# A change to a kernel

A Trainium2 kernel in raw Bass. Each change is traced through the code before it is run; then its result is given, and at the end why.

## The inputs

From the reference program:

~~~python
kernel_name = 'mk_audio_tower_d1_tok_aud1d256_r4_f6013a'
~~~

The reference program's inputs, by name, type and shape:

~~~text
x: float32 [16, 4000]
L0_attn_Wq: float32 [64, 512]
L0_attn_Wk: float32 [64, 512]
L0_attn_Wv: float32 [64, 512]
L0_attn_Wo: float32 [512, 64]
L0_ffn_sW1: float32 [64, 64]
L0_ffn_sb1: float32 [64]
L0_ffn_sW2: float32 [64, 128]
L0_ffn_sb2: float32 [128]
L0_ffn_sW3: float32 [128, 64]
L0_ffn_sb3: float32 [64]
L0_ffn_eW1: float32 [4, 64, 128]
L0_ffn_eb1: float32 [4, 128]
L0_ffn_eW2: float32 [4, 128, 64]
L0_ffn_eb2: float32 [4, 64]
L0_ffn_eW3: float32 [4, 64, 64]
L0_ffn_eb3: float32 [4, 64]
L0_ffn_gW: float32 [64, 4]
L0_ffn_gb: float32 [4]
~~~

## The kernel

This version passes the check below. Parts that the changes do not touch are left out, as marked.

~~~python
from contextlib import ExitStack
import numpy as np
import concourse.bass as bass
from concourse import mybir
ALU = mybir.AluOpType
ACT = mybir.ActivationFunctionType
F32 = mybir.dt.float32
F16 = mybir.dt.float16
I32 = mybir.dt.int32
AX_X = mybir.AxisListType.X
NB, NS = 16, 4000
UP, WIN = 4, 64
HOP = WIN // UP
# ... lines 14 to 19 stand in the diff
NG = NB // 2
TB = 2 * P
TG = 2 * TB
# ... lines 23 to 29 stand in the diff
    at, out = 0, {}
    for name, n in sizes:
        out[name] = (at, at + n)
        at += n
    return out, at
CF, NCF = columns([("interp", 128), ("ident", 128), ("dft", 128), ("fold4", 128), ("minus_low", 1)])
CH, NCH = columns([("ident", 128), ("spread", 4 * 128)])
WA, NWA = columns([("q", H * F), ("k", H * F), ("v", H * F), ("o", H * F)])
WF, NWF = columns([("w1", E * 128 + F), ("gate", E), ("w2", E * F), ("w2s", 2 * 128), ("w3", 3 * F),
                   ("b1", E + 1), ("b2", 3), ("gb", E), ("b3", 2 * F)])
NV = 4 * E + 2
KV = 72
def constants():
    a = -0.75
    cf = np.zeros((128, NCF), np.float32)
    cf[:, slice(*CF["ident"])] = np.eye(128)
    for c in range(2):
        for i in range(HOP):
            for j in range(UP):
                for k in range(4):
                    t = abs(j / UP - (k - 1))
                    w = ((a + 2) * t - (a + 3)) * t * t + 1 if t <= 1 else ((a * t - 5 * a) * t + 8 * a) * t - 4 * a
                    cf[c * HOP + i + k, CF["interp"][0] + c * WIN + UP * i + j] += w
    n = np.arange(WIN)
# ... lines 54 to 62 stand in the diff
            cf[k, at + k] += 1
            cf[R, at + k] -= 2 if k else 1
            if k:
                cf[F - k, at + k] += 1
    for c in range(2):
        for v in range(2, 4):
            cf[c * NV + v * E:c * NV + v * E + E, CF["minus_low"][0]] = -1
        cf[c * NV + 4 * E + 1, CF["minus_low"][0]] = -1
    ch = np.zeros((128, NCH), np.float16)
    ch[:, slice(*CH["ident"])] = np.eye(128)
    for pair in range(2):
        for c in range(2):
            for v in range(2):
                for e in range(2):
                    at = CH["spread"][0] + (2 * pair + c) * 128 + e * F
                    ch[c * NV + v * E + 2 * pair + e, at:at + F] = 1
    return cf, ch
def build(nc, x, cf_in, ch_in, wa_in, wf_in, out, y_dram):
    with ExitStack() as ctx:
        def sb(name, shape, dt=F32):
            return ctx.enter_context(nc.sbuf_tensor(name, shape, dt))
        def sem(name):
            return ctx.enter_context(nc.semaphore(name))
        cf = sb("cf", [128, NCF])
        ch = sb("ch", [128, NCH], F16)
        wa = sb("wa", [F, NWA])
        wf = sb("wf", [128, NWF])
        area = sb("area", [128, 3 * NB * P + 2 * NB * F])
        tapsT = area[:, 0:NB * P]
        poly = area[:, NB * P:2 * NB * P]
        gauss = area[:, 2 * NB * P:3 * NB * P]
# ... lines 94 to 112 stand in the diff
        outW = sb("outW", [128, 2, F])
        XT = sb("XT", [128, 3, TG], F16)
        YP = sb("YP", [128, 2, 2, 2, TG], F16)
        YS = sb("YS", [128, 3, H, TG], F16)
        probs = sb("probs", [P, 3, 4, TB])
        ZS = sb("ZS", [128, 2, 2, TG])
        AO = sb("AO", [128, TB])
        h2 = sb("h2", [P, NB * 2, F])
# ... lines 121 to 133 left out
        w16 = sb("w16", [P, NB, KV], F16)
        WT = sb("WT", [KV, NB, P], F16)
# ... lines 136 to 138 left out
        ps = ctx.enter_context(nc.psum_tensor("ps", [128, 8, 512], F32))
        def half_bank(n, rows, tiles):
            return ps[0:rows, n, :].bitcast(F16)[:, 0:tiles * 128].rearrange("p (t n) -> p t n", t=tiles)
        ident = cf[:, slice(*CF["ident"])]
# ... lines 143 to 156 stand in the diff
        xt_mm, xt_cp, y_mm, y_hi, y_lo = (sem(s) for s in ("xt_mm", "xt_cp", "y_mm", "y_hi", "y_lo"))
        y_out = [[sem(f"y_out{i}_{k}") for k in range(2)] for i in range(2)]
        y_in = [[sem(f"y_in{i}_{k}") for k in range(2)] for i in range(3)]
        yd_mm, yd_hi, yd_lo = (sem(s) for s in ("yd_mm", "yd_hi", "yd_lo"))
        s_mm, s_act, z_mm, z_cp = (sem(s) for s in ("s_mm", "s_act", "z_mm", "z_cp"))
        ao_mm, ao_cp, ta_mm, h2_done = (sem(s) for s in ("ao_mm", "ao_cp", "ta_mm", "h2_done"))
        mirrored, packed = sem("mirrored"), sem("packed")
        ln_dve, ln_pool, x2s_done, x2t_mm, x2t_cp = (sem(s) for s in ("ln_dve", "ln_pool", "x2s_done", "x2t_mm", "x2t_cp"))
        w1_split, gate_mm, gate_dve, gate_act, b3_hi = (
            sem(s) for s in ("w1_split", "gate_mm", "gate_dve", "gate_act", "b3_hi"))
        route_done, wt_mm, wt_cp = (sem(s) for s in ("route_done", "wt_mm", "wt_cp"))
        l1_mm, l1_act, l1_dve, l2_mm, l2_act = (sem(s) for s in ("l1_mm", "l1_act", "l1_dve", "l2_mm", "l2_act"))
        wb_mm, mix_done, l3_mm, fo_cp, to_mm, res_done = (
            sem(s) for s in ("wb_mm", "mix_done", "l3_mm", "fo_cp", "to_mm", "res_done"))
# ... lines 171 to 186 stand in the diff
                    stage_read(sp, g - 3, k)
                sp.wait_ge(y_lo, 2 * g + k - 1)
                sp.dma_start(y_dram[g % 3][:, :, k, :], YP[:, g % 2, :, k, :]).then_inc(y_out[g % 2][k], 16)
            def read_back(g, k):
                sp.wait_ge(y_out[g % 2][k], 16 * ((g + 1) // 2))
                if g >= 3:
                    sp.wait_ge(s_mm, 8 * (g - 3) + 4 * (k + 1))
                stage = y_dram[g % 3]
                for hl in range(2):
                    for copy in range(2):
                        row = 64 * hl + R * copy
                        src = bass.AP(stage.tensor, stage.offset + (2 * hl + k) * TG,
                                      [[4 * TG, R], [R * 4 * TG, 4], [1, TG]])
                        sp.dma_start(YS[row:row + R, g % 3, 4 * k:4 * k + 4, :], src).then_inc(y_in[g % 3][k], 16)
# ... lines 201 to 205 left out
            for g in range(NG):
                sp.wait_ge(res_done, g + 1)
                sp.dma_start(out[2 * g:2 * g + 2, 0:NW - 1, :].rearrange("b (p c) f -> p b (c f)", c=2),
                             res[0:P - 1, g % 2].rearrange("p b c f -> p b (c f)")).then_inc(out_done[g % 2], 16)
                sp.dma_start(out[2 * g:2 * g + 2, NW - 1, :].rearrange("(a b) f -> a b f", a=1),
                             res[P - 1:P, g % 2, :, 0, :]).then_inc(out_done[g % 2], 16)
            for k in range(2):
                sp.wait_ge(out_done[k], 32 * (NG // 2))
        @block.tensor
        def _(pe):
            mm = nc.tensor.matmul
            def keep_warm(count):
                for _ in range(count):
# ... lines 219 to 236 stand in the diff
                           start=True, stop=True)
# ... lines 238 to 262 stand in the diff
                    pe.wait_ge(const16_in, 16)
                else:
                    pe.wait_ge(xs_pool, g)
                if g >= 1:
                    pe.wait_ge(xt_cp, g)
                if g >= 4:
# ... lines 269 to 275 stand in the diff
                                                ident16[0:P, 0:P])
                t.then_inc(xt_mm, 1)
            def y_project(g, k):
# ... lines 279 to 285 stand in the diff
                    last = mm(ps[R * i:R * i + R, 6, 0:TG], scoreP[:, k, i, :], XT[:, g % 3, :],
                              start=True, stop=True)
                last.then_inc(y_mm, 1)
# ... lines 289 to 299 stand in the diff
                g, t = divmod(n, 8)
                (bb, half), cj = unit_of[t // 2], t % 2
# ... lines 302 to 305 left out
                for j in range(2):
                    if g == 0:
                        pe.wait_ge(yd_lo, 4 * half + 2 * j + 2)
                    for c in range(4):
                        k0, k1 = R * c, min(R * c + R, P)
                        last = mm(ps[k0:k1, 2 * (n % 2) + j, 0:TG].rearrange("p (h n) -> p h n", h=2),
# ... lines 312 to 314 left out
                last.then_inc(s_mm, 1)
            def mix(n):
# ... lines 317 to 319 left out
                keys = P - cj
                pe.wait_ge(s_act, n + 1)
# ... lines 322 to 328 stand in the diff
                              start=(cj == 0), stop=(cj == 1))
                last.then_inc(z_mm, 1)
            def attn_out(g):
                pe.wait_ge(z_cp, 4 * g + 4)
                for half in range(2):
                    for c in range(2):
                        for o in range(2):
                            at = F * c + R * o
                            z = ZS[:, g % 2, half, :].rearrange("p (b c n) -> p b c n", b=2, c=2)[:, :, c, :]
                            last = mm(ps[at:at + R, 7, 0:TB].rearrange("p (b n) -> p b n", b=2),
                                      outW[:, half, R * o:R * o + R], z, start=(half == 0), stop=(half == 1))
                last.then_inc(ao_mm, 1)
            def attn_out_T(g):
                pe.wait_ge(ao_cp, g + 1)
                for bb in range(2):
                    for c in range(4):
                        q0, q1 = R * c, min(R * c + R, P)
                        last = mm(ps[q0:q1, 7, bb * 128:(bb + 1) * 128], AO[:, bb * P + q0:bb * P + q1], ident,
                                  start=True, stop=True)
                last.then_inc(ta_mm, 1)
            def x2_transpose(g):
# ... lines 350 to 353 left out
                xt = half_bank(7, 128, 4)
                for i in range(4):
                    for c in range(4):
                        last = nc.tensor.transpose(xt[R * c:R * c + R, i, 0:P], x2s[:, g % 2, i, R * c:R * c + R],
                                                   ident16[0:P, 0:P])
                last.then_inc(x2t_mm, 1)
            def gates(r):
                bank = 6 + r
# ... lines 362 to 365 left out
                for i in range(NB):
                    row = NB * r + i
                    last = mm(ps[0:P, bank, 2 * i * E:2 * (i + 1) * E],
                              X2T[:, row // 4, (row % 4) * P:(row % 4 + 1) * P],
                              wg[:].rearrange("p k e -> p (k e)"), start=True, stop=True)
                last.then_inc(gate_mm, 1)
            def routing_T(r):
                pe.wait_ge(route_done, r + 1)
                pe.wait_ge(w16_set, 1)
                wt = half_bank(6 + r, KV, 8)
                for b in range(8):
# ... lines 377 to 397 stand in the diff
                    y_project(2, n - 7)
                if t == (3 if g == 1 else 0) and 1 <= g < NG - 2:
                    x_transpose(g + 2)
                if t == (4 if g == 1 else 1) and 1 <= g < NG - 2:
                    y_project(g + 2, 0)
                if t == (5 if g == 1 else 3) and 1 <= g < NG - 2:
                    y_project(g + 2, 1)
                if t == (4 if g == 1 else 2) and g >= 1:
                    if g + 2 < NG:
                        pe.wait_ge(xt_cp, g + 3)
# ... lines 408 to 418 left out
            def layer1(g, e):
# ... lines 420 to 426 left out
                for k, w in enumerate((w1h, w1l)):
                    for c in range(2):
                        if e < E:
                            last = mm(ps[F * c:F * c + F, n % 3, 0:TG], w[:, e * 128 + F * c:e * 128 + F * c + F],
                                      X2T[:, g, :], start=(k == 0), stop=(k == 1))
                        else:
                            last = mm(ps[F * c:F * c + F, n % 3, 0:TB].rearrange("p (b n) -> p b n", b=2),
# ... lines 434 to 437 left out
            def layer2(g, k):
# ... lines 439 to 441 left out
                if k < 2:
# ... lines 443 to 445 left out
                    for j in range(2):
                        e = 2 * k + j
                        last = mm(ps[F * j:F * j + F, 3 + n % 2, 0:TG],
                                  wf[:, WF["w2"][0] + e * F:WF["w2"][0] + (e + 1) * F], H1[:, g % 2, e, :],
                                  start=True, stop=True)
                else:
                    pe.wait_ge(l1_dve, 2 * g + 2)
                    for c in range(2):
                        for m in range(2):
                            at = WF["w2s"][0] + c * 128 + F * m
                            o = ps[F * m:F * m + F, 3 + n % 2, 0:TG].rearrange("p (b c n) -> p b c n", b=2, c=2)
                            last = mm(o[:, :, c, :], wf[:, at:at + F],
# ... lines 458 to 460 left out
            def spread(g, k):
# ... lines 462 to 466 left out
                for c in range(2):
                    for e in range(2):
                        at = CH["spread"][0] + (2 * k + c) * 128 + F * e
                        o = ps[F * e:F * e + F, 5, 0:TG].rearrange("p (b c n) -> p b c n", b=2, c=2)[:, :, c, :]
                        last = mm(o, ch[0:KV, at:at + F], WT[:, 2 * g:2 * g + 2, :], start=True, stop=True)
# ... lines 472 to 487 left out
            def result_T(g):
                pe.wait_ge(fo_cp, g + 1)
                for bb in range(2):
                    for c in range(2):
                        q0, q1 = F * c, min(F * c + F, P)
                        last = mm(ps[q0:q1, OUT_BANK[g], bb * 128:(bb + 1) * 128],
# ... lines 494 to 547 left out
        dve1_at = {}
        gate_at = {}
        class Steps:
            def __init__(self, eng, s):
                self.eng, self.s, self.n = eng, s, 0
            def done(self, ins):
                ins.then_inc(self.s, 1)
                self.n += 1
                return self.n
            def wait(self, n=None):
                self.eng.wait_ge(self.s, self.n if n is None else n)
        @block.vector
# ... lines 560 to 612 stand in the diff
                st.wait(st.done(v.tensor_reduce(norm[:, 0, rows], of[:, rows, 0:NBIN], AX_X, ALU.add)))
                st.done(v.scalar_tensor_tensor(norm[:, 2, rows], norm[:, 0, rows], 2.0, norm[:, 1, rows],
                                               ALU.mult, ALU.subtract))
# ... lines 616 to 660 stand in the diff
                if g >= 3:
                    dve.wait_ge(y_out[g % 2][k], 16 * ((g - 1) // 2))
                if g >= 2:
                    v.tensor_copy(YP[:, g % 2, 0, k, :], ps[:, 6, 0:TG]).then_inc(y_hi, 1)
                dve.wait_ge(y_hi, m + 1)
                v.tensor_tensor(YP[:, g % 2, 1, k, :], ps[:, 6, 0:TG], YP[:, g % 2, 0, k, :],
                                ALU.subtract).then_inc(y_lo, 1)
# ... lines 668 to 679 left out
            def add_attention(g):
# ... lines 681 to 683 left out
                v.scalar_tensor_tensor(h2[:, rows, :], ps[0:P, 7, 0:4 * F].rearrange("p (t f) -> p t f", f=F), 0.0,
                                       tok[:, rows, :], ALU.max, ALU.add).then_inc(h2_done, 1)
# ... lines 686 to 741 left out
            def gate_gap(r):
                gst.wait()
# ... lines 744 to 749 left out
            def gate_rows(r):
# ... lines 751 to 759 left out
                gst.done(v.tensor_tensor(wv[:, :, :, E:2 * E], weight, wv[:, :, :, 0:E], ALU.subtract))
                v.tensor_tensor(wv[:, :, :, 3 * E:4 * E], weight, wv[:, :, :, 0:E], ALU.subtract).then_inc(route_done, 1)
            def routing_take(r):
                dve.wait_ge(wt_mm, r + 1)
                v.tensor_copy(WT[:, 8 * r:8 * r + 8, :], half_bank(6 + r, KV, 8)[:, :, 0:P]).then_inc(wt_cp, 1)
            def head_low(h):
                dve.wait_ge(yd_hi, h + 1)
# ... lines 767 to 789 stand in the diff
            centre(later)
            z_take(0, 1)
            dve.wait_ge(square_done, 1)
            total(later, masked)
            variance(later)
            z_take(0, 2)
            x_take(2)
            y_take(2, 0)
# ... lines 798 to 905 left out
                if g == 3:
                    routing_take(1)
# ... lines 908 to 980 stand in the diff
                fn(gt[:, 2], gt[:, 0], ACT.Sigmoid, scale=-1.0).then_inc(gate_act, 1)
            def gap_sigmoids(r):
                act.wait_ge(gate_dve, gate_at["gap", r])
                fn(gs[:, 5], gs[:, 4], ACT.Sigmoid).then_inc(gate_act, 1)
                fn(gs[:, 6], gs[:, 4], ACT.Sigmoid, scale=-1.0).then_inc(gate_act, 1)
            for n in range(8 * NG):
                act.wait_ge(s_mm, n + 1)
                if n >= 3:
                    act.wait_ge(z_mm, n - 2)
# ... lines 990 to 1003 stand in the diff
                    gap_sigmoids(0)
            def relu1(g, e):
# ... lines 1006 to 1009 left out
                fn(H1[:, g % 2, e, :], ps[:, n % 3, 0:TG], ACT.Relu,
                   bias=wf[:, WF["b1"][0] + e:WF["b1"][0] + e + 1]).then_inc(l1_act, 1)
            def relu2(g, k):
# ... lines 1013 to 1016 left out
                dst = H2r[:, g % 2, k, :] if k < 2 else H2[:, g % 2, 2, :]
                fn(dst, ps[:, 3 + n % 2, 0:TG], ACT.Relu,
                   bias=wf[:, WF["b2"][0] + k:WF["b2"][0] + k + 1]).then_inc(l2_act, 1)
# ... lines 1020 to 1031 left out
        def _(pool):
            v = nc.gpsimd
            v.memset(warm[:], 0.0).then_inc(warm_set, 1)
# ... lines 1035 to 1051 stand in the diff
                v.tensor_tensor(norm[:, 4, rows], norm[:, 3, rows], half_neg[0:P, rows],
                                ALU.pow).then_inc(rstd_done, 1)
            def split_rows(g):
                rows = slice(4 * g, 4 * g + 4)
                pool.wait_ge(rstd_done, min(g + 1, 5))
                v.tensor_tensor(xn[:, rows, :], mag[:, rows, 0:R],
                                norm[:, 4, rows].unsqueeze(2).broadcast_to([P, 4, R]), ALU.mult).then_inc(xn_pool, 1)
                high, low, twice = parts(rows)
# ... lines 1060 to 1062 left out
                v.tensor_tensor(low, twice, high, ALU.subtract).then_inc(xs_pool, 1)
            def norm2(g):
                pool.wait_ge(ln_dve, 3 * g + 2)
                v.tensor_tensor(lnsq[:], ln[:], ln[:], ALU.mult).then_inc(ln_pool, 1)
                pool.wait_ge(ln_dve, 3 * g + 3)
                v.tensor_scalar(lnst[:, 3, :], lnst[:, 2, :], 1.0 / F, EPS, ALU.mult, ALU.add).then_inc(ln_pool, 1)
# ... lines 1069 to 1071 left out
                v.tensor_tensor(x2[:], ln[:], lnst[:, 4, :].unsqueeze(2).broadcast_to([P, 4, F]),
                                ALU.mult).then_inc(ln_pool, 1)
                pool.wait_ge(ln_pool, 5 * g + 4)
                if g >= 2:
                    pool.wait_ge(x2t_mm, g - 1)
                v.tensor_copy(x2s[:, g % 2, :, 0:F], x2[:]).then_inc(ln_pool, 1)
# ... lines 1078 to 1089 stand in the diff
            pool.wait_ge(w1_split, 1)
            v.tensor_tensor(w1l[:], wf[:, 0:E * 128 + F + E], w1h[:], ALU.subtract).then_inc(w1_split, 1)
            b3 = wf[0:KV, slice(*WF["b3"])]
            v.tensor_copy(b3h[:], b3).then_inc(b3_hi, 1)
            pool.wait_ge(b3_hi, 1)
            v.tensor_scalar(b3h[:], b3h[:], cf[0:KV, slice(*CF["minus_low"])], None, ALU.mult).then_inc(b3_hi, 1)
            pool.wait_ge(b3_hi, 2)
            v.tensor_tensor(b3s[:], b3h[:], b3, ALU.add).then_inc(w1_split, 1)
# ... lines 1098 to 1106 left out
            for rows in (slice(0, 12), later):
                pool.wait_ge(dve1, dve1_at["token", later.start if rows == later else third.start])
                v.tensor_copy(tok[:, rows, NBIN:F], tok[:, rows, NBIN - 2:0:-1]).then_inc(mirrored, 1)
# ... lines 1110 to 1114 left out
def stacked(*blocks):
    return np.concatenate([a for a, n in blocks for _ in range(n)], axis=0)
def kernel(**inputs):
    import concourse.bacc as bacc
    from concourse.bass_utils import run_bass_kernel_spmd
    a = {k: np.asarray(v) for k, v in inputs.items()}
# ... lines 1121 to 1127 stand in the diff
        wf[rows:rows + block.shape[0], c0:c0 + block.shape[1]] = block
    for half in range(2):
# ... lines 1130 to 1144 left out
    put("gb", 0, 0, np.broadcast_to(ffn["gb"][None, :], (128, E)))
    last_bias = stacked((ffn["eb3"], 4), (ffn["sb3"][None, :], 2))
    for c in range(2):
# ... lines 1148 to 1155 stand in the diff
    out = nc.dram_tensor("tower_out", (NB, NW, F), F32, kind="ExternalOutput").ap()
    y_stage = [nc.dram_tensor(f"y_stage{i}", (128, 2, 2, TG), F16, kind="Internal").ap() for i in range(3)]
    build(nc, *aps, out, y_stage)
    r = run_bass_kernel_spmd(nc, [arrays], core_ids=[0])
    return r.results[0]["tower_out"]
~~~

## The check

Each version is built for the chip and then run in the instruction-level simulator with its race detector on. The run must end, and the outputs must be finite and agree with the reference within bounds. A version can fail by a data race, a semaphore race, a deadlock, NaN or inf, wrong values, a read of memory that it has not written, or a refusal by the build. The simulator fills memory that was never written with NaN and refuses most reads of bytes that still belong to an earlier tile.

## Change 1, to the kernel above

~~~diff
--- before.py
+++ after.py
@@ -14,6 +14,7 @@
 NW = (UP * (NS - 1) + 1 - WIN) // WIN + 1
 P = (NW + 1) // 2
 TAP = 2 * HOP + 3
+TAPS = 36
 NBIN = WIN // 2 + 1
 F, H, E = WIN, 8, 4
 R = F // 2
@@ -23,7 +24,7 @@
 QSCALE = 64.0
 SCORE_SCALE = float(F) ** 0.5 / QSCALE
 ALPHA, BETA = 0.12, 0.9
-HEAD_BANK = (2, 3, 5, 6, 4, 7, 5, 4)
+HEAD_BANK = (2, 3, 4, 5, 7, 4, 5, 7)
 EPS = 1e-5
 OUT_BANK = (NG - 1) * (6,) + (7,)
 def columns(sizes):
@@ -54,9 +55,9 @@
     for c in range(2):
         at = CF["dft"][0] + c * WIN
         for k in range(NBIN):
-            cf[c * WIN + n, at + k] = np.cos(2 * np.pi * n * k / WIN)
+            cf[c * WIN + n, at + k] = 0.5 * np.cos(2 * np.pi * n * k / WIN)
         for k in range(1, NBIN - 1):
-            cf[c * WIN + n, at + NBIN + k - 1] = np.sin(2 * np.pi * n * k / WIN)
+            cf[c * WIN + n, at + NBIN + k - 1] = 0.5 * np.sin(2 * np.pi * n * k / WIN)
     for r in range(4):
         at = CF["fold4"][0] + r * R
         for k in range(R):
@@ -94,19 +95,19 @@
         spec2 = area[0:P, 3 * NB * P:].rearrange("p (t f) -> p t f", f=F)
         H1 = area[:, 0:2 * (E + 1) * TG].rearrange("p (s e n) -> p s e n", s=2, e=E + 1)
         H2 = area[:, 2 * (E + 1) * TG:2 * (E + 4) * TG].rearrange("p (s k n) -> p s k n", s=2, k=3)
-        mag = sb("mag", [P, NB * 2, NBIN])
+        square7 = sb("square7", [128, NB * P])
+        mag = sb("mag", [P, NB * 2, NBIN + 1])
         masked = sb("masked", [P, NB * 2, NBIN])
         dist = sb("dist", [P, NB * 2, NBIN])
         tok = sb("tok", [P, NB * 2, F])
-        stat = sb("stat", [P, 2, NB * 2])
         norm = sb("norm", [P, 8, NB * 2])
         xn = sb("xn", [P, NB * 2, R])
         xs = sb("xs", [P, NB * 2, 4 * R], F16)
         half_neg = sb("half_neg", [128, 2 * NB])
         warm = sb("warm", [128, 128], F16)
-        idle = sb("idle", [1, 1])
-        wqT = sb("wqT", [F, H, 128])
-        wkT = sb("wkT", [F, H, R])
+        idle = sb("idle", [1, 5])
+        wqT = sb("wqT", [128, H // 2, 128])
+        wkT = sb("wkT", [128, H // 2, R])
         wvT = sb("wvT", [F, H, R])
         scoreW = sb("scoreW", [128, H, 4, R], F16)
         scoreP = sb("scoreP", [128, 2, 4, R], F16)
@@ -143,14 +144,14 @@
         ident16 = ch[:, slice(*CH["ident"])]
         interp_in, const_in, const16_in, attn_w_in, ffn_w_in = (
             sem(s) for s in ("interp_in", "const_in", "const16_in", "attn_w_in", "ffn_w_in"))
-        taps_in = [sem(f"taps_in{q}") for q in range(4)]
+        taps_in = [sem(f"taps_in{q}") for q in range(2)]
         w16_set = sem("w16_set")
-        warm_set, idle_set, pad_set, interp_mm, gsq_done, gauss_done, poly_dve, poly_act, sum_pool, sum_dve = (
-            sem(s) for s in ("warm_set", "idle_set", "pad_set", "interp_mm", "gsq_done", "gauss_done", "poly_dve",
-                             "poly_act", "sum_pool", "sum_dve"))
-        level_pool, over_pool, masked_pool = (sem(s) for s in ("level_pool", "over_pool", "masked_pool"))
+        warm_set, idle_set, interp_mm, gsq_done, gauss_done, poly_done, sum_done = (
+            sem(s) for s in ("warm_set", "idle_set", "interp_mm", "gsq_done", "gauss_done", "poly_done", "sum_done"))
         dft_mm, sq_done, act1, dve1 = (sem(s) for s in ("dft_mm", "sq_done", "act1", "dve1"))
-        wfold_mm, wfold_cp, wprod_mm, wprod_cp = (sem(s) for s in ("wfold_mm", "wfold_cp", "wprod_mm", "wprod_cp"))
+        wfold_mm, vfold_mm, wq_cp, wk_cp, wv_cp, wprod_mm, wprod_hi, wprod_lo, wout_mm, wout_cp = (
+            sem(s) for s in ("wfold_mm", "vfold_mm", "wq_cp", "wk_cp", "wv_cp", "wprod_mm", "wprod_hi", "wprod_lo",
+                             "wout_mm", "wout_cp"))
         xn_pool = sem("xn_pool")
         xs0_done, xs_pool, half_set, square_done, rstd_done = (
             sem(s) for s in ("xs0_done", "xs_pool", "half_set", "square_done", "rstd_done"))
@@ -171,16 +172,14 @@
         out_done = [sem("out_done0"), sem("out_done1")]
         block = ctx.enter_context(nc.Block())
         first, others, third, later = slice(0, 8), slice(8, 2 * NB), slice(8, 12), slice(12, 2 * NB)
-        middle, last = slice(8, 20), slice(20, 2 * NB)
+        second, rest = slice(8, 16), slice(16, 2 * NB)
         unit_of = [(bb, half) for half in range(2) for bb in range(2)]
         def stage_read(eng, g, k):
             eng.wait_ge(y_in[g % 3][k], 64 * ((g - 1) // 3 + 1))
         @block.sync
         def _(sp):
-            for q in range(4):
-                cols = slice(4 * q * P, 4 * (q + 1) * P)
-                sp.wait_ge(pad_set, q + 1)
-                sp.dma_start(tapsT[0:TAP, cols], x[:, cols]).then_inc(taps_in[q], 16)
+            for i, cols in enumerate((slice(0, 4 * P), slice(4 * P, NB * P))):
+                sp.dma_start(tapsT[0:TAPS, cols], x[:, cols]).then_inc(taps_in[i], 16)
             sp.dma_start(wf[:], wf_in).then_inc(ffn_w_in, 16)
             def send(g, k):
                 if g >= 4:
@@ -219,18 +218,16 @@
                     mm(ps[:, 0, :].rearrange("p (a n) -> p a n", a=4), warm[:],
                        warm[:].unsqueeze(1).broadcast_to([128, 4, 128]), start=True, stop=True)
             pe.wait_ge(warm_set, 1)
-            keep_warm(8)
+            keep_warm(5)
             pe.wait_ge(interp_in, 16)
             for q in range(4):
-                pe.wait_ge(taps_in[q], 16)
-                mm(ps[:, 4 + q, 0:4 * P], cf[:, slice(*CF["interp"])], tapsT[:, 4 * q * P:4 * (q + 1) * P],
+                if q < 2:
+                    pe.wait_ge(taps_in[q], 16)
+                mm(ps[:, 4 + q, 0:4 * P], cf[0:TAPS, slice(*CF["interp"])], tapsT[0:TAPS, 4 * q * P:4 * (q + 1) * P],
                    start=True, stop=True).then_inc(interp_mm, 1)
             pe.wait_ge(const_in, 16)
             for q in range(4):
-                if q < 2:
-                    pe.wait_ge(sum_pool, q + 1)
-                else:
-                    pe.wait_ge(sum_dve, q - 1)
+                pe.wait_ge(sum_done, q + 1)
                 for i in range(4):
                     b = 4 * q + i
                     t = mm(ps[0:P, q, i * 128:(i + 1) * 128], poly[:, b * P:(b + 1) * P], cf[:, slice(*CF["dft"])],
@@ -238,25 +235,33 @@
                 t.then_inc(dft_mm, 1)
             pe.wait_ge(attn_w_in, 16)
             fold4 = cf[0:F, slice(*CF["fold4"])]
+            for p in range(H // 2):
+                mm(ps[:, 4, p * 128:(p + 1) * 128], wa[:, WA["q"][0] + p * 128:WA["q"][0] + (p + 1) * 128], fold4,
+                   start=True, stop=True)
+            for p in range(H // 2):
+                t = mm(ps[:, 5, p * R:(p + 1) * R], wa[:, WA["k"][0] + p * 128:WA["k"][0] + (p + 1) * 128],
+                       fold4[:, 0:R], start=True, stop=True)
+            t.then_inc(wfold_mm, 1)
+            pe.wait_ge(sq_done, 4)
             for h in range(H):
-                mm(ps[0:F, 4 + h // 4, (h % 4) * 128:(h % 4 + 1) * 128],
-                   wa[:, WA["q"][0] + h:WA["q"][1]:H], fold4, start=True, stop=True)
+                t = mm(ps[0:F, 3, h * R:(h + 1) * R], wa[:, WA["v"][0] + h * F:WA["v"][0] + (h + 1) * F],
+                       fold4[:, 0:R], start=True, stop=True)
+            t.then_inc(vfold_mm, 1)
+            pe.wait_ge(wq_cp, 1)
+            pe.wait_ge(wk_cp, 1)
             for h in range(H):
-                mm(ps[0:F, 6, h * R:(h + 1) * R], wa[:, WA["k"][0] + h:WA["k"][1]:H], fold4[:, 0:R],
-                   start=True, stop=True)
-            for h in range(H):
-                t = mm(ps[0:F, 7, h * R:(h + 1) * R], wa[:, WA["v"][0] + h:WA["v"][1]:H], fold4[:, 0:R],
+                k0 = F * (h % 2)
+                t = mm(ps[:, 6 + h % 2, (h // 2) * 128:(h // 2 + 1) * 128].rearrange("p (r f) -> p r f", r=4),
+                       wqT[k0:k0 + F, h // 2, :], wkT[k0:k0 + F, h // 2, :].unsqueeze(1).broadcast_to([F, 4, R]),
                        start=True, stop=True)
-            t.then_inc(wfold_mm, 1)
-            pe.wait_ge(wfold_cp, 3)
-            for h in range(H):
-                mm(ps[:, 4 + h // 4, (h % 4) * 128:(h % 4 + 1) * 128].rearrange("p (r f) -> p r f", r=4), wqT[:, h, :],
-                   wkT[:, h, :].unsqueeze(1).broadcast_to([F, 4, R]), start=True, stop=True)
+            t.then_inc(wprod_mm, 1)
+            pe.wait_ge(wv_cp, 1)
             for h in range(H):
                 at = R * (h % 4)
-                t = mm(ps[at:at + R, 6, (h // 4) * F:(h // 4 + 1) * F], wvT[:, h, :],
+                t = mm(ps[at:at + R, 2, (h // 4) * F:(h // 4 + 1) * F], wvT[:, h, :],
                        wa[:, WA["o"][0] + h * F:WA["o"][0] + (h + 1) * F], start=True, stop=True)
-            t.then_inc(wprod_mm, 1)
+            t.then_inc(wout_mm, 1)
+            keep_warm(8)
             def x_transpose(g):
                 if g == 0:
                     pe.wait_ge(xs0_done, 1)
@@ -269,7 +274,7 @@
                     pe.wait_ge(h2_done, g - 3)
                 if g >= 5:
                     pe.wait_ge(x2t_cp, g - 4)
-                xt = half_bank(7, 128, 4)
+                xt = half_bank(7 if g else 1, 128, 4)
                 for i in range(4):
                     for c in range(4):
                         t = nc.tensor.transpose(xt[R * c:R * c + R, i, 0:P], xs[:, 4 * g + i, R * c:R * c + R],
@@ -279,7 +284,6 @@
                 pe.wait_ge(xt_cp, g + 1)
                 if g == 1 and k == 0:
                     pe.wait_ge(packed, 1)
-                    pe.wait_ge(yd_lo, 4)
                 else:
                     pe.wait_ge(y_lo, 2 * g + k - 2)
                 for i in range(4):
@@ -289,11 +293,12 @@
             def y_direct(h):
                 if h == 0:
                     pe.wait_ge(xt_cp, 1)
-                    pe.wait_ge(wprod_cp, 4)
-                if h == 5:
+                    pe.wait_ge(wprod_lo, 2)
+                    pe.wait_ge(wout_cp, 1)
+                if h == 4:
                     pe.wait_ge(xt_cp, 2)
-                if h >= 6:
-                    pe.wait_ge(yd_lo, 3 if h == 6 else 5)
+                if h >= 5:
+                    pe.wait_ge(yd_lo, h - 2)
                 mm(ps[:, HEAD_BANK[h], 0:TG], scoreW[:, h].rearrange("p r f -> p (r f)"), XT[:, 0, :],
                    start=True, stop=True).then_inc(yd_mm, 1)
             def scores(n):
@@ -322,7 +327,9 @@
                 if cj == 0 and 4 * g + u >= 2:
                     pe.wait_ge(z_cp, 4 * g + u - 1)
                 if n == 0:
-                    pe.wait_ge(yd_lo, H)
+                    pe.wait_ge(yd_lo, 6)
+                if n == 2:
+                    pe.wait_ge(yd_lo, 7)
                 for hh in range(4):
                     last = mm(ps[R * hh:R * hh + R, 4 + bb, half * TB:(half + 1) * TB],
                               xn[0:keys, 4 * g + 2 * bb + cj, :], probs[0:keys, n % 3, hh, :],
@@ -377,21 +384,20 @@
                     last = nc.tensor.transpose(wt[:, b, 0:P], w16[:, 8 * r + b, :], ident16[0:P, 0:P])
                 last.then_inc(wt_mm, 1)
             x_transpose(0)
-            for h in range(5):
+            for h in range(4):
                 y_direct(h)
             x_transpose(1)
+            y_project(1, 0)
             for n in range(8 * NG):
                 g, t = divmod(n, 8)
                 scores(n)
                 if n >= 2:
                     mix(n - 2)
                 if n == 0:
-                    y_direct(5)
-                    y_project(1, 0)
-                    y_direct(6)
+                    for h in range(4, 7):
+                        y_direct(h)
+                    y_project(1, 1)
                     y_direct(7)
-                if n == 1:
-                    y_project(1, 1)
                 if n == 6:
                     x_transpose(2)
                 if n in (7, 8):
@@ -560,53 +566,54 @@
         def _(dve):
             v = nc.vector
             for q in range(4):
-                v.memset(tapsT[:, 4 * q * P:4 * (q + 1) * P], 0.0).then_inc(pad_set, 1)
-            r = 0.5 ** 0.5
-            for q in range(2):
                 cols = slice(4 * q * P, 4 * (q + 1) * P)
                 dve.wait_ge(gsq_done, q + 1)
-                v.tensor_scalar(poly[:, cols], ps[:, 4 + q, 0:4 * P], 1.3, r, ALU.add, ALU.mult).then_inc(poly_dve, 1)
-                dve.wait_ge(poly_dve, 2 * q + 1)
-                v.tensor_tensor(poly[:, cols], poly[:, cols], poly[:, cols], ALU.mult).then_inc(poly_dve, 1)
-            for q in (2, 3):
-                cols = slice(4 * q * P, 4 * (q + 1) * P)
-                dve.wait_ge(poly_act, q - 1)
+                v.scalar_tensor_tensor(poly[:, cols], ps[:, 4 + q, 0:4 * P], 4.0, square7[:, cols],
+                                       ALU.mult, ALU.add).then_inc(poly_done, 1)
+                dve.wait_ge(poly_done, q + 1)
                 dve.wait_ge(gauss_done, q + 1)
-                v.tensor_tensor(poly[:, cols], poly[:, cols], gauss[:, cols], ALU.add).then_inc(sum_dve, 1)
+                v.scalar_tensor_tensor(poly[:, cols], poly[:, cols], 1.2, gauss[:, cols],
+                                       ALU.add, ALU.add).then_inc(sum_done, 1)
             st = Steps(dve, dve1)
-            def wide(row, rows, n, of=stat):
+            def wide(row, rows, n, of):
                 return of[:, row, rows].unsqueeze(2).broadcast_to([P, rows.stop - rows.start, n])
-            for rows in (first, others):
-                dve.wait_ge(sq_done, 1 if rows == first else 4)
+            def peaks(rows):
+                return mag[:, rows, NBIN:NBIN + 1].broadcast_to([P, rows.stop - rows.start, NBIN])
+            def power(rows, q):
+                dve.wait_ge(sq_done, q)
                 dve1_at["power", rows.start] = st.done(
                     v.tensor_tensor(spec2[:, rows, 1:NBIN - 1], spec2[:, rows, 1:NBIN - 1],
                                     spec2[:, rows, NBIN:F], ALU.add))
-            for i, rows in enumerate((first, others)):
-                dve.wait_ge(act1, i + 1)
-                dve1_at["peak", rows.start] = st.done(
-                    v.tensor_reduce(stat[:, 0, rows], mag[:, rows, :], AX_X, ALU.max))
-                if rows == first:
-                    st.wait()
-                    dve1_at["over"] = st.done(
-                        v.scalar_tensor_tensor(masked[:, rows, :], wide(0, rows, NBIN), -ALPHA, mag[:, rows, :],
-                                               ALU.mult, ALU.add))
+            def over(rows):
+                dve1_at["over", rows.start] = st.done(
+                    v.scalar_tensor_tensor(masked[:, rows, :], peaks(rows), -ALPHA, mag[:, rows, 0:NBIN],
+                                           ALU.mult, ALU.add))
             def distance(rows):
+                st.wait(st.done(v.tensor_tensor(masked[:, rows, :], masked[:, rows, :], mag[:, rows, 0:NBIN], ALU.mult)))
                 dve1_at["dist", rows.start] = st.done(
-                    v.scalar_tensor_tensor(dist[:, rows, :], wide(0, rows, NBIN), -BETA, masked[:, rows, :],
+                    v.scalar_tensor_tensor(dist[:, rows, :], peaks(rows), -BETA, masked[:, rows, :],
                                            ALU.mult, ALU.add))
-            def clip(rows):
-                st.done(v.scalar_tensor_tensor(masked[:, rows, :], wide(0, rows, NBIN), BETA, masked[:, rows, :],
-                                               ALU.mult, ALU.min))
+            power(first, 1)
+            st.wait()
+            dve1_at["peak"] = st.done(
+                v.tensor_reduce(spec2[:, first, NBIN], spec2[:, first, 0:NBIN], AX_X, ALU.max))
+            power(second, 2)
+            power(rest, 4)
+            dve.wait_ge(act1, 1)
+            over(first)
+            dve.wait_ge(wfold_mm, 1)
+            v.tensor_copy(wqT[:].rearrange("p a n -> p (a n)"), ps[:, 4, :]).then_inc(wq_cp, 1)
+            dve.wait_ge(act1, 2)
+            st.wait(st.done(v.tensor_reduce(mag[:, others, NBIN], mag[:, others, 0:NBIN], AX_X, ALU.max)))
+            over(others)
             dve.wait_ge(act1, 3)
-            st.wait(st.done(v.tensor_tensor(masked[:, first, :], masked[:, first, :], mag[:, first, :], ALU.mult)))
             distance(first)
-            clip(first)
-            dve.wait_ge(wfold_mm, 1)
-            v.tensor_copy(wqT[:].rearrange("p (a h) n -> p a (h n)", a=2), ps[0:F, 4:6, :]).then_inc(wfold_cp, 1)
+            dve.wait_ge(act1, 4)
+            distance(others)
             def soft_minimum(rows):
                 st.wait()
                 dve1_at["token", rows.start] = st.done(
-                    v.tensor_tensor(tok[:, rows, 0:NBIN], masked[:, rows, :], dist[:, rows, :], ALU.add))
+                    v.tensor_tensor(tok[:, rows, 0:NBIN], masked[:, rows, :], dist[:, rows, :], ALU.subtract))
             def total(rows, of):
                 st.wait()
                 st.done(v.tensor_tensor(norm[:, 1, rows], of[:, rows, 0], of[:, rows, R], ALU.add))
@@ -616,45 +623,39 @@
             def centre(rows):
                 st.wait()
                 dve1_at["centred", rows.start] = st.done(
-                    v.scalar_tensor_tensor(mag[:, rows, :], wide(2, rows, NBIN, norm), -1.0 / F,
+                    v.scalar_tensor_tensor(mag[:, rows, 0:NBIN], wide(2, rows, NBIN, norm), -1.0 / F,
                                            tok[:, rows, 0:NBIN], ALU.mult, ALU.add))
             def square(rows):
                 st.wait()
-                st.done(v.tensor_tensor(masked[:, rows, :], mag[:, rows, :], mag[:, rows, :], ALU.mult))
+                st.done(v.tensor_tensor(masked[:, rows, :], mag[:, rows, 0:NBIN], mag[:, rows, 0:NBIN], ALU.mult))
             def variance(rows):
                 st.wait()
                 dve1_at["variance", rows.start] = st.done(
                     v.tensor_scalar(norm[:, 3, rows], norm[:, 2, rows], 1.0 / F, EPS, ALU.mult, ALU.add))
-            dve.wait_ge(act1, 6)
+            dve.wait_ge(act1, 5)
             soft_minimum(first)
             total(first, tok)
             centre(first)
             square(first)
             total(first, masked)
             variance(first)
-            dve.wait_ge(act1, 7)
-            n = st.done(v.tensor_tensor(masked[:, last, :], masked[:, last, :], mag[:, last, :], ALU.mult))
-            dve.wait_ge(masked_pool, 1)
-            st.wait(n)
-            distance(others)
+            dve.wait_ge(wprod_hi, 1)
+            for k in range(2):
+                low = scoreW[F:128].rearrange("p (i k) r f -> p k i (r f)", k=2)[:, k]
+                v.scalar_tensor_tensor(low, ps[F:128, 6 + k, :].rearrange("p (i n) -> p i n", i=4), QSCALE, low,
+                                       ALU.mult, ALU.subtract).then_inc(wprod_lo, 1)
             rows = slice(0, 4)
             dve.wait_ge(rstd_done, 1)
             st.wait(st.done(v.tensor_tensor(xn[:, rows, :], mag[:, rows, 0:R], wide(4, rows, R, norm), ALU.mult)))
             high, low, twice = parts(rows)
             st.wait(st.done(v.tensor_copy(high, twice)))
             v.tensor_tensor(low, twice, high, ALU.subtract).then_inc(xs0_done, 1)
-            dve.wait_ge(wprod_cp, 2)
-            for k in range(2):
-                v.scalar_tensor_tensor(scoreW[F:128, 4 * k:4 * k + 4].rearrange("p h r f -> p (h r f)"),
-                                       ps[F:128, 4 + k, :], QSCALE,
-                                       scoreW[F:128, 4 * k:4 * k + 4].rearrange("p h r f -> p (h r f)"),
-                                       ALU.mult, ALU.subtract).then_inc(wprod_cp, 1)
             def x_take(g):
                 dve.wait_ge(xt_mm, g + 1)
                 if g >= 3:
                     dve.wait_ge(s_mm, 8 * (g - 2))
                 v.tensor_copy(XT[:, g % 3, :].rearrange("p (t n) -> p t n", t=4),
-                              half_bank(7, 128, 4)[:, :, 0:P]).then_inc(xt_cp, 1)
+                              half_bank(7 if g else 1, 128, 4)[:, :, 0:P]).then_inc(xt_cp, 1)
             def y_take(g, k):
                 m = 2 * g + k - 2
                 dve.wait_ge(y_mm, m + 1)
@@ -767,23 +768,24 @@
                 v.tensor_tensor(YS[F:128, 0, h, :], ps[F:128, HEAD_BANK[h], 0:TG], YS[F:128, 0, h, :],
                                 ALU.subtract).then_inc(yd_lo, 1)
             x_take(0)
-            clip(others)
-            for h in range(4):
-                head_low(h)
+            head_low(0)
+            head_low(1)
             x_take(1)
-            dve.wait_ge(act1, 10)
+            head_low(2)
+            head_low(3)
+            y_take(1, 0)
+            head_low(4)
+            dve.wait_ge(act1, 6)
             soft_minimum(third)
-            head_low(4)
+            head_low(5)
             total(third, tok)
-            head_low(5)
+            head_low(6)
+            y_take(1, 1)
+            head_low(7)
             centre(third)
-            head_low(6)
-            y_take(1, 0)
             square(third)
-            head_low(7)
             total(third, masked)
             variance(third)
-            y_take(1, 1)
             soft_minimum(later)
             z_take(0, 0)
             total(later, tok)
@@ -908,73 +910,64 @@
         @block.scalar
         def _(act):
             n_interp = CF["interp"][1]
-            act.dma_start(cf[:, 0:n_interp], cf_in[:, 0:n_interp]).then_inc(interp_in, 16)
+            act.dma_start(cf[0:TAPS, 0:n_interp], cf_in[0:TAPS, 0:n_interp]).then_inc(interp_in, 16)
             act.dma_start(cf[:, n_interp:], cf_in[:, n_interp:]).then_inc(const_in, 16)
             act.dma_start(wa[:], wa_in).then_inc(attn_w_in, 16)
             act.dma_start(ch[:], ch_in).then_inc(const16_in, 16)
             fn = nc.scalar.activation
-            r = 0.5 ** 0.5
-            def gauss_square(q):
+            for q in range(4):
+                cols = slice(4 * q * P, 4 * (q + 1) * P)
                 act.wait_ge(interp_mm, q + 1)
-                fn(gauss[:, 4 * q * P:4 * (q + 1) * P], ps[:, 4 + q, 0:4 * P], ACT.Square, bias=-0.7).then_inc(gsq_done, 1)
-            def gauss_exp(q):
-                cols = slice(4 * q * P, 4 * (q + 1) * P)
+                fn(square7[:, cols], ps[:, 4 + q, 0:4 * P], ACT.Square, bias=-0.7).then_inc(gsq_done, 1)
                 act.wait_ge(gsq_done, q + 1)
-                fn(gauss[:, cols], gauss[:, cols], ACT.Exp, bias=float(np.log(0.5)), scale=-0.5).then_inc(gauss_done, 1)
-            def poly_square(q):
-                fn(poly[:, 4 * q * P:4 * (q + 1) * P], ps[:, 4 + q, 0:4 * P], ACT.Square,
-                   bias=1.3 * r, scale=r).then_inc(poly_act, 1)
-            gauss_square(0)
-            gauss_exp(0)
-            gauss_square(1)
-            gauss_square(2)
-            gauss_exp(1)
-            poly_square(2)
-            gauss_exp(2)
-            gauss_square(3)
-            poly_square(3)
-            gauss_exp(3)
-            act.wait_ge(idle_set, 1)
-            fn(idle[:], idle[:], ACT.Sqrt)
-            for q in range(4):
+                fn(gauss[:, cols], square7[:, cols], ACT.Exp, scale=-0.5).then_inc(gauss_done, 1)
+            def spectrum_square(q):
                 act.wait_ge(dft_mm, q + 1)
                 fn(spec2[:, 8 * q:8 * q + 8, :], ps[0:P, q, :].rearrange("p (t f) -> p t f", f=F),
                    ACT.Square).then_inc(sq_done, 1)
-            for rows in (first, others):
-                act.wait_ge(dve1, dve1_at["power", rows.start])
-                fn(mag[:, rows, :], spec2[:, rows, 0:NBIN], ACT.Sqrt).then_inc(act1, 1)
-            def distance_terms(rows, n):
+            spectrum_square(0)
+            spectrum_square(1)
+            act.wait_ge(idle_set, 1)
+            fn(idle[:, 1:2], idle[:, 0:1], ACT.Sqrt)
+            spectrum_square(2)
+            spectrum_square(3)
+            act.wait_ge(dve1, dve1_at["peak"])
+            fn(mag[:, first, :], spec2[:, first, 0:NBIN + 1], ACT.Sqrt).then_inc(act1, 1)
+            act.wait_ge(dve1, dve1_at["power", rest.start])
+            fn(mag[:, others, 0:NBIN], spec2[:, others, 0:NBIN], ACT.Sqrt).then_inc(act1, 1)
+            fn(idle[:, 2:3], idle[:, 0:1], ACT.Sigmoid)
+            def mask(rows):
+                act.wait_ge(dve1, dve1_at["over", rows.start])
+                fn(masked[:, rows, :], masked[:, rows, :], ACT.Sigmoid).then_inc(act1, 1)
+            def distance_plus(rows):
                 act.wait_ge(dve1, dve1_at["dist", rows.start])
-                fn(dist[:, rows, :], dist[:, rows, :], ACT.Abs).then_inc(act1, 1)
-                act.wait_ge(act1, n + 1)
-                fn(dist[:, rows, :], dist[:, rows, :], ACT.Sigmoid).then_inc(act1, 1)
-            def distance_log(rows, n):
-                act.wait_ge(act1, n + 2)
-                fn(dist[:, rows, :], dist[:, rows, :], ACT.Ln).then_inc(act1, 1)
-            act.wait_ge(dve1, dve1_at["over"])
-            fn(masked[:, first, :], masked[:, first, :], ACT.Sigmoid).then_inc(act1, 1)
+                fn(dist[:, rows, :], dist[:, rows, :], ACT.Softplus).then_inc(act1, 1)
+            mask(first)
             act.wait_ge(wfold_mm, 1)
-            for dst, bank in ((wkT, 6), (wvT, 7)):
-                fn(dst[:].rearrange("p h n -> p (h n)"), ps[0:F, bank, 0:H * R], ACT.Copy).then_inc(wfold_cp, 1)
-            distance_terms(first, 3)
-            distance_log(first, 3)
-            act.wait_ge(over_pool, 1)
-            fn(masked[:, others, :], masked[:, others, :], ACT.Sigmoid).then_inc(act1, 1)
+            fn(wkT[:].rearrange("p a n -> p (a n)"), ps[:, 5, 0:H // 2 * R], ACT.Copy).then_inc(wk_cp, 1)
+            mask(others)
+            fn(idle[:, 3:4], idle[:, 0:1], ACT.Softplus)
+            distance_plus(first)
+            distance_plus(others)
+            act.wait_ge(vfold_mm, 1)
+            fn(wvT[:].rearrange("p h n -> p (h n)"), ps[0:F, 3, 0:H * R], ACT.Copy).then_inc(wv_cp, 1)
             act.wait_ge(wprod_mm, 1)
-            fn(scoreW[:].rearrange("p (a h) r f -> p a (h r f)", a=2), ps[:, 4:6, :], ACT.Copy,
-               scale=QSCALE).then_inc(wprod_cp, 1)
-            fn(outW[:].rearrange("p a f -> p (a f)"), ps[:, 6, 0:2 * F], ACT.Copy).then_inc(wprod_cp, 1)
-            distance_terms(others, 7)
-            distance_log(others, 7)
+            fn(scoreW[:].rearrange("p (i k) r f -> p k i (r f)", k=2), ps[:, 6:8, :].rearrange("p k (i n) -> p k i n", i=4),
+               ACT.Copy, scale=QSCALE).then_inc(wprod_hi, 1)
+            fn(idle[:, 4:5], idle[:, 0:1], ACT.Sigmoid)
+            act.wait_ge(wout_mm, 1)
+            fn(outW[:].rearrange("p a f -> p (a f)"), ps[:, 2, 0:2 * F], ACT.Copy).then_inc(wout_cp, 1)
             def second_high(k):
                 act.wait_ge(y_mm, k + 1)
                 fn(YP[:, 1, 0, k, :], ps[:, 6, 0:TG], ACT.Copy).then_inc(y_hi, 1)
             def head_high(h):
                 act.wait_ge(yd_mm, h + 1)
                 fn(YS[:, 0, h, :], ps[:, HEAD_BANK[h], 0:TG], ACT.Copy).then_inc(yd_hi, 1)
-            for h in range(5):
+            for h in range(4):
                 head_high(h)
-            fn(idle[:], idle[:], ACT.Sigmoid)
+            second_high(0)
+            head_high(4)
+            head_high(5)
             def gate_sigmoids(r):
                 act.wait_ge(gate_dve, gate_at["logits", r])
                 fn(gt[:, 1], gt[:, 0], ACT.Sigmoid).then_inc(gate_act, 1)
@@ -990,14 +983,12 @@
                 fn(probs[:, n % 3].rearrange("p (j h) n -> p j (h n)", j=2), ps[0:P, 2 * (n % 2):2 * (n % 2) + 2, 0:TG],
                    ACT.Sigmoid, scale=SCORE_SCALE).then_inc(s_act, 1)
                 if n == 0:
-                    for h in range(5, H):
-                        head_high(h)
-                    second_high(0)
-                if n == 1:
+                    head_high(6)
                     second_high(1)
-                if n == 5:
+                    head_high(7)
+                if n == 6:
                     act.wait_ge(dve1, dve1_at["centred", later.start])
-                    fn(masked[:, later, :], mag[:, later, :], ACT.Square).then_inc(square_done, 1)
+                    fn(masked[:, later, :], mag[:, later, 0:NBIN], ACT.Square).then_inc(square_done, 1)
                 if n == 8 * (NG - 2) + 4:
                     gate_sigmoids(0)
                 if n == 8 * (NG - 1) + 7:
@@ -1035,17 +1026,6 @@
             v.memset(half_neg[:], -0.5).then_inc(half_set, 1)
             v.memset(idle[:], 0.0).then_inc(idle_set, 1)
             v.memset(w16[:, :, 2 * NV:KV], 0.0).then_inc(w16_set, 1)
-            for q in range(2):
-                cols = slice(4 * q * P, 4 * (q + 1) * P)
-                pool.wait_ge(poly_dve, 2 * q + 2)
-                pool.wait_ge(gauss_done, q + 1)
-                v.tensor_tensor(poly[:, cols], poly[:, cols], gauss[:, cols], ALU.add).then_inc(sum_pool, 1)
-            def wide(row, rows, n, of=stat):
-                return of[:, row, rows].unsqueeze(2).broadcast_to([P, rows.stop - rows.start, n])
-            pool.wait_ge(dve1, dve1_at["peak", others.start])
-            v.tensor_scalar(stat[:, 1, others], stat[:, 0, others], -ALPHA, None, ALU.mult).then_inc(level_pool, 1)
-            pool.wait_ge(level_pool, 1)
-            v.tensor_tensor(masked[:, others, :], wide(1, others, NBIN), mag[:, others, :], ALU.add).then_inc(over_pool, 1)
             pool.wait_ge(half_set, 1)
             def inverse_deviation(rows, of):
                 pool.wait_ge(dve1, dve1_at["variance", of.start])
@@ -1078,12 +1058,10 @@
                 pool.wait_ge(ln_pool, 5 * g + 5)
                 v.tensor_tensor(x2s[:, g % 2, :, F:2 * F], x2[:], x2s[:, g % 2, :, 0:F],
                                 ALU.subtract).then_inc(x2s_done, 1)
-            pool.wait_ge(act1, 7)
-            v.tensor_tensor(masked[:, middle, :], masked[:, middle, :], mag[:, middle, :], ALU.mult).then_inc(masked_pool, 1)
             inverse_deviation(slice(0, 4), first)
             inverse_deviation(slice(4, 8), first)
             split_rows(1)
-            pool.wait_ge(wprod_cp, 4)
+            pool.wait_ge(wprod_lo, 2)
             v.tensor_copy(scoreP[:], scoreW[:, :, 0, :].rearrange("p (k i) r -> p k i r", k=2)).then_inc(packed, 1)
             pool.wait_ge(ffn_w_in, 16)
             v.tensor_copy(w1h[:], wf[:, 0:E * 128 + F + E]).then_inc(w1_split, 1)
@@ -1121,7 +1099,8 @@
     ffn = {k[len("L0_ffn_"):]: v for k, v in a.items() if k.startswith("L0_ffn_")}
     f32 = np.float32
     wo = a["L0_attn_Wo"].reshape(F, H * F)
-    wa = np.concatenate([a["L0_attn_Wq"], a["L0_attn_Wk"], a["L0_attn_Wv"], wo], axis=1)
+    by_head = [a["L0_attn_W" + c].reshape(F, F, H).transpose(0, 2, 1).reshape(F, H * F) for c in "qkv"]
+    wa = np.concatenate([*by_head, wo], axis=1)
     wf = np.zeros((128, NWF), f32)
     def put(name, at, rows, block):
         c0 = WF[name][0] + at
@@ -1148,8 +1127,10 @@
         put("b3", c * F, c * NV, last_bias)
     cf, ch = constants()
     padded = np.pad(a["x"], ((0, 0), (1, 2 * HOP)), mode="edge")
-    taps = np.stack([padded[:, s:s + 2 * HOP * P:2 * HOP] for s in range(TAP)])
-    arrays = {"x_in": np.ascontiguousarray(taps.reshape(TAP, NB * P)), "cf_in": cf, "ch_in": ch,
+    taps = np.zeros((TAPS, NB, P), f32)
+    for s in range(TAP):
+        taps[s] = padded[:, s:s + 2 * HOP * P:2 * HOP]
+    arrays = {"x_in": taps.reshape(TAPS, NB * P), "cf_in": cf, "ch_in": ch,
               "wa_in": np.ascontiguousarray(wa), "wf_in": wf}
     nc = bacc.Bacc("TRN2", target_bir_lowering=False, num_devices=1)
     aps = [nc.dram_tensor(n, v.shape, mybir.dt.from_np(v.dtype), kind="ExternalInput").ap() for n, v in arrays.items()]
~~~

### Trace

1. Hunks in order.
- Constants: `TAPS = 36`; `HEAD_BANK` becomes (2,3,4,5,7,4,5,7); the dft columns are halved.
- Buffers: new `square7`; `mag` gains a column; `stat` goes; `idle` is [1,5]; `wqT`/`wkT` become 128 partitions by head pairs.
- Semaphores: two `taps_in`; `poly_done`, `sum_done`, `vfold_mm`, `wq_cp`, `wk_cp`, `wv_cp`, `wprod_hi`/`wprod_lo`, `wout_mm`/`wout_cp`.
- Sync: two tap DMAs of 36 rows, no pad memset.
- PE: K=36 interpolation; folds in banks 4, 5, 3; products in 6, 7; output product in 2; `keep_warm(8)` in bank 0; first transpose in bank 1; new order and waits for `y_direct`, `y_project`, `mix`.
- DVE: new polynomial, peak, distance and softmin; new interleaving.
- ACT: Softplus replaces Abs/Sigmoid/Ln; reordered heads.
- Pool: sums and masks removed.
- Host: weights by head, padded taps.

2. Sizes: NW=249, P=125, TAP=35, TB=250, TG=500, NBIN=33. The interpolation's highest used row is 16+15+3=34, inside 36. `cf[0:TAPS, 0:n_interp]` and `tapsT[0:TAPS, ...]` are both fully loaded; row 35 is zero from `np.zeros`. Rows 36 to 127 of `tapsT` stay unwritten, but the matmul takes `tapsT[0:TAPS, ...]`. The second DMA covers columns 500 to 1999, so `if q < 2` waits suffice for q=2,3. The last host tap reads 34+32*124=4002, below 4033.

3. Polynomial: (x-0.7)^2 + 4x + 1.2 = x^2+2.6x+1.69 = (x+1.3)^2. Adding exp(-(x-0.7)^2/2) and halving in the dft gives the old value. DVE reads bank 4+q after `gsq_done` q+1, so ACT has finished that bank. The second DVE op waits `poly_done` and `gauss_done`. PE waits `sum_done` q+1. Both `square7` readers follow its write.

4. Weight folds. Column f*H+h becomes h*F+f through `transpose(0, 2, 1)`, so 128 columns from p*128 hold heads 2p and 2p+1. The output partition is 64*(h%2)+f, which is what `wqT[k0:k0+F, h//2, :]` reads. Banks 4 and 5 are free since `sum_done` 4. The v fold takes bank 3 after `sq_done` 4. Bank 4 gives 4*128 columns to `wqT`; bank 5 gives 128 to `wkT`.

5. Could the products collide? Even heads use rows 0-63 and odd heads rows 64-127, two row tiles that can overlap in time. The Trainium skill's tiling warning forbids two row tiles in one bank × quadrant at once. The code writes `ps[:, 6 + h % 2, ...]`, so even heads go to bank 6 and odd to bank 7. The next product writes bank 2 and waits `wv_cp`. The suspicion closes there.

6. Copy out: `(i k)` with k=2 makes head 2i+k; the PSUM view gives bank 6+k, column block i. They match. Both APs have three free dims. DVE's low part waits `wprod_hi`, has one PSUM input, and yields QSCALE*ps-high on partitions 64-127. `outW` now reads bank 2 at the same rows and columns as written, after `wout_mm`.

7. `keep_warm(8)` writes bank 0, whose reader finished at `sq_done` 4. `x_transpose(0)` writes bank 1, also read by then. `x_take(0)` reads bank 1, and `scores(0)` overwrites it only after `y_direct(0)` waited `xt_cp` 1.

8. Spectrum: `power(first, 1)` covers rows 0-7, which is q=0; second is q=1; rest waits 4. The peak goes over column 33 of `spec2`, a sine square that `power` has read, with `st.wait()` between. The square root of 34 columns fills `mag[first]` including the peak. For others ACT writes 33 columns; DVE writes column 33 by the reduce and waits before `over(others)`. Every `peaks` read is therefore written. `"power", 8` names second, but ACT looks up `rest.start`=16, which counts all earlier steps.

9. `act1` counts: Sqrt 1 and 2, masks 3 and 4, Softplus 5 and 6. DVE waits 1 for `over(first)`, 2 for the reduce, 3 and 4 for distances, 5 for `soft_minimum(first)`, 6 for third and later. All match. ACT's `mask(first)` needs `over(first)`, issued before DVE waits `wfold_mm`, which PE gives without needing either.

10. Softmin: with a=masked and b=0.9*peak, min(a,b)+ln sigmoid|a-b| equals a-softplus(a-b). `dist` holds a-b and the token is `masked` minus it. Could Softplus overflow? The argument is at most about 0.1*peak, and the DC bin is of order 100, so it is near 10. A large negative argument gives 0. The skill does not list Softplus by name; its list ends in "…", so legality is not settled by it.

11. Head banks. Heads 0-3 use 2,3,4,5, freed by `wout_cp`, `wv_cp`, `wq_cp`, `wk_cp`. `x_transpose(1)` in bank 7 and `y_project(1,0)` in bank 6 follow `wprod_lo` 2. Head 4 in bank 7 waits `xt_cp` 2; head 5 in bank 4 waits `yd_lo` 3; head 6 in bank 5 waits 4; head 7 in bank 7 waits 5, after head 4. `scores(1)` uses banks 2,3 behind `yd_lo` 2 and 4. `mix(0)` in bank 4 waits 6, after head 5; `mix(2)` in bank 5 waits 7, after head 6. `scores(4)` waits 8, so `x_transpose(2)` in bank 7 at n=6 follows head 7. Bank 6 no longer holds a head, so the removed `yd_lo` 4 wait guards nothing.

12. Is there a cycle? PE: heads 0-3, transpose 1, project (1,0), scores 0, heads 4-6, project (1,1), head 7. DVE: take 0, low 0-1, take 1, low 2-3, `y_take(1,0)`, low 4-6, `y_take(1,1)`, low 7. ACT: high 0-3, second 0, high 4-5, sigmoid 0, high 6, second 1, high 7. `scores(0)` needs `yd_lo` 4, reached before `y_take(1,0)`. Low 4 and 5 need nothing from sigmoid 0. Project (1,1) needs `y_lo` 1; head 7 needs `yd_lo` 5. Each is issued earlier on its engine. `packed` needs Pool's `split_rows(1)`, fed by `variance(first)`. No cycle.

13. At n=6 ACT squares `later` after `centred`. DVE first does `z_take(0,1)`, fed by mixes 2 and 3 at n=4,5, then waits `square_done`. ACT at n=6 needs `scores(6)`, which precedes `mix(4)` and `x_transpose(2)` on PE; it wants `yd_lo` 8, already given. `x_transpose(2)` needs `variance(third)`, issued earlier. The internal waits of `scores` are left out but unchanged.

14. `idle` columns 1-4 are each written once and column 0 only read, after `idle_set`. Growth of `square7` is 8000 bytes, partly offset by `wqT` and `wkT`. The visible uses of `wide` all pass `norm`; the Pool's removed `wide` has no printed user.

15. No fault is found. The riskiest new access is the bank reuse by heads 5 to 7 and `mix`, closed by `pe.wait_ge(yd_lo, h - 2)` and the `yd_lo` 6 and 7 waits. The residual risk is Softplus support or an unprinted line. The forecast is a pass.

Verdict before the run: it passes the check (chance of passing: 84 in 100).

### Result

The version passed the check. It also gave the right result on a Trainium2 chip.

## Why change 1 passed

A near version failed with a data race:

~~~text
RaceCondition: Single-core race (core 0)
READ(idle) without proper synchronization with prior op WRITE(idle) which is Activation instruction #20, but this READ is only synchronized with Activation instructions through #19.
Prior Instruction I-3085 : ACT Activation out=[dt.float32@idle_set:[[1, 1], [1, 1]]] in=[dt.float32@idle_set:[[1, 1], [1, 1]], 0, 1, 0] func=ActivationFunctionType.Sigmoid 
Current Instruction I-3092 : ACT Activation out=[dt.float32@idle_set:[[1, 1], [1, 1]]] in=[dt.float32@idle_set:[[1, 1], [1, 1]], 0, 1, 0] func=ActivationFunctionType.Softplus 
~~~

From that version to this one:

~~~diff
--- before.py
+++ after.py
@@ -106,5 +106,5 @@
         half_neg = sb("half_neg", [128, 2 * NB])
         warm = sb("warm", [128, 128], F16)
-        idle = sb("idle", [1, 1])
+        idle = sb("idle", [1, 5])
         wqT = sb("wqT", [128, H // 2, 128])
         wkT = sb("wkT", [128, H // 2, R])
@@ -929,5 +929,5 @@
             spectrum_square(1)
             act.wait_ge(idle_set, 1)
-            fn(idle[:], idle[:], ACT.Sqrt)
+            fn(idle[:, 1:2], idle[:, 0:1], ACT.Sqrt)
             spectrum_square(2)
             spectrum_square(3)
@@ -936,5 +936,5 @@
             act.wait_ge(dve1, dve1_at["power", rest.start])
             fn(mag[:, others, 0:NBIN], spec2[:, others, 0:NBIN], ACT.Sqrt).then_inc(act1, 1)
-            fn(idle[:], idle[:], ACT.Sigmoid)
+            fn(idle[:, 2:3], idle[:, 0:1], ACT.Sigmoid)
             def mask(rows):
                 act.wait_ge(dve1, dve1_at["over", rows.start])
@@ -947,5 +947,5 @@
             fn(wkT[:].rearrange("p a n -> p (a n)"), ps[:, 5, 0:H // 2 * R], ACT.Copy).then_inc(wk_cp, 1)
             mask(others)
-            fn(idle[:], idle[:], ACT.Softplus)
+            fn(idle[:, 3:4], idle[:, 0:1], ACT.Softplus)
             distance_plus(first)
             distance_plus(others)
@@ -955,5 +955,5 @@
             fn(scoreW[:].rearrange("p (i k) r f -> p k i (r f)", k=2), ps[:, 6:8, :].rearrange("p k (i n) -> p k i n", i=4),
                ACT.Copy, scale=QSCALE).then_inc(wprod_hi, 1)
-            fn(idle[:], idle[:], ACT.Sigmoid)
+            fn(idle[:, 4:5], idle[:, 0:1], ACT.Sigmoid)
             act.wait_ge(wout_mm, 1)
             fn(outW[:].rearrange("p a f -> p (a f)"), ps[:, 2, 0:2 * F], ACT.Copy).then_inc(wout_cp, 1)
~~~

The place most easily broken is the set of four dummy activations on `idle`. In the near version each read and wrote the same single element.

The message names the pair: Sigmoid I-3085 writes `idle`, and Softplus I-3092 reads it while synchronized only through Activation instruction #19, the write being #20. The code agrees. The last wait between them that leads back to ACT is in `mask(others)`, on `over(others)`. DVE issued that after `dve.wait_ge(act1, 2)`, which is met by the Sqrt of `mag[:, others, 0:NBIN]`, issued just before the dummy Sigmoid. Nothing carries the Sigmoid's own completion.

Here `fn(idle[:, 2:3], idle[:, 0:1], ACT.Sigmoid)` and `fn(idle[:, 3:4], idle[:, 0:1], ACT.Softplus)` write different columns and read only column 0. Pool's memset filled that column, and `act.wait_ge(idle_set, 1)` orders it.

The rule that same-engine order does not order a read after a write comes from the message. The Trainium skill's VectorE page agrees, reporting stale reads there and for a ScalarE accumulator output used as `scale`.

The passing kernel also reused `idle[:]`, for Sqrt and then Sigmoid. The `dve1` and `act1` waits between them, reaching ACT work issued after the Sqrt, protected it.

The trace in hindsight. Step 14 closed the deciding place, in one line, though step 15 ranked the bank reuse as riskier.

Step 14 is false in "columns 1-4 are each written once": `v.memset(idle[:], 0.0)` writes them too, so each is written twice, ordered by `idle_set`.

Step 13 is false in "The internal waits of `scores` are left out": `pe.wait_ge(yd_lo, 4 * half + 2 * j + 2)` is printed, and step 11 uses it.

Step 10's "of order 100" for the DC bin is a guess. Step 13 leans on the left-out body of `z_take`.

The result settles the open Softplus question for the build, the simulator and, by its own run, the chip.

To carry over. When dummy activations are added to switch ScalarE table sets, check that none reads or rewrites an element an earlier one wrote unless a wait or an explicit drain covers that earlier instruction's own completion.
